# A change to a kernel

A Trainium2 kernel in raw Bass. Each change is traced through the code before it is run; then its result is given, and at the end why.

## The inputs

The reference program's inputs, by name, type and shape:

~~~text
x: float32 [2, 256, 512]
ctx_4096: float32 [2, 512, 512]
g_xattn: float32 [2]
g_ffn: float32 [2]
L0_xattn_Wq: float32 [512, 4096]
L0_xattn_Wk: float32 [512, 1024]
L0_xattn_Wv: float32 [512, 1024]
L0_xattn_Wo: float32 [4096, 512]
L0_xattn_q_norm_w: float32 [128]
L0_xattn_k_norm_w: float32 [128]
L0_ffn_gate_w: float32 [512, 8]
L0_ffn_up_w: float32 [512, 1024]
L0_ffn_down_w: float32 [1024, 512]
L0_ffn_fc1_w: float32 [512, 256]
L0_ffn_fc2_w: float32 [256, 512]
L0_ffn_expert_w: float32 [256, 256]
L0_ffn_ln_gamma: float32 [512]
L0_ffn_ln_beta: float32 [512]
L1_xattn_Wq: float32 [512, 512]
L1_xattn_Wk: float32 [512, 128]
L1_xattn_Wv: float32 [512, 128]
L1_xattn_Wo: float32 [512, 512]
L1_ffn_w_gate: float32 [256, 512]
L1_ffn_s_wgate: float32 [256]
L1_ffn_w_up: float32 [256, 512]
L1_ffn_s_wup: float32 [256]
L1_ffn_w_down: float32 [512, 256]
L1_ffn_s_wdown: float32 [512]
L1_ffn_inv_gate: float32 [512]
L1_ffn_inv_up: float32 [512]
L1_ffn_inv_inter: float32 [256]
~~~

## The kernel

This version passes the check below. Parts that the changes do not touch are left out, as marked.

~~~python
from contextlib import ExitStack
import concourse.bass as bass
from concourse import mybir
fp32 = mybir.dt.float32
f32r = mybir.dt.float32r
bf16 = mybir.dt.bfloat16
ALU = mybir.AluOpType
ACT = mybir.ActivationFunctionType
AX = mybir.AxisListType
P = 128
B, SQ, SC, HID = 2, 256, 512, 512
ROWS = B * SQ
# ... lines 13 to 15 left out
GRP = HEADS // KVH
SKV = SC + SQ
KVT = SKV // P
NKT = B * KVT
LATENT_TILES = [b * KVT + SC // P + i for b in range(B) for i in range(SQ // P)]
CTX_TILES = [b * KVT + i for b in range(B) for i in range(SC // P)]
D1 = HID // HEADS
INT0, LAT, NE = 1024, 256, 8
INT1 = 256
KV1 = KVH * D1
RMS_EPS, LN_EPS, QMAX = 1e-6, 1e-5, 127.0
ROUND = 12582912.0
def f32(ap):
    return ap.bitcast(fp32)
# ... lines 30 to 37 left out
def rsqrt_rows(pool, out, var, add, half, step, base=0):
    pool.tensor_scalar(out, var, add, None, ALU.add).then_inc(step, 1)
    pool.wait_ge(step, base + 1)
    pool.tensor_tensor(out, out, half, ALU.pow).then_inc(step, 1)
# ... lines 42 to 45 left out
def prep(nc, S, ctx, A):
    sb, sem = S.sb_in(ctx), S.sem_in(ctx)
    stage = sb("ctx_stage", [P, KT, B * SC], fp32)
# ... lines 49 to 51 left out
    half = sb("p_half", [P, RT], fp32)
    bank = [S.psum_in(ctx)(f"p_bank{i}", [P, 512], fp32) for i in range(2)]
# ... lines 54 to 57 left out
    with nc.Block() as block:
        @block.sync
        def _(sp):
            sp.dma_start(S.X[:], A.x.rearrange("b (t p) d -> p (b t) d", p=P)).then_inc(x_in, 16)
            S.load_wq(sp, 0)
            for b in range(B):
                sp.dma_start(stage[:, :, b * SC:(b + 1) * SC],
# ... lines 65 to 67 left out
        def _(pool):
# ... lines 69 to 77 left out
            zero = S.zero[:].unsqueeze(1).to_broadcast([P, KT, GRP * D0])
# ... lines 79 to 82 left out
        def _(act):
# ... lines 84 to 87 left out
            for t, tile in enumerate(LATENT_TILES):
                act.wait_ge(tr_done, t + 1)
                act.activation(S.kvH[:, :, tile * P:(tile + 1) * P],
                               bank[t % 2][:].rearrange("p (k n) -> p k n", k=KT), ACT.Copy).then_inc(hi_done, 1)
            for i, tile in enumerate(CTX_TILES):
                act.wait_ge(ctx_in[i // (SC // P)], 16)
# ... lines 94 to 98 left out
        def _(dve):
            dve.wait_ge(x_in, 16)
            layernorm_stats(dve, S.X, stats, mv, stats_done)
            dve.wait_ge(rstd_step, 2)
            for t in range(RT):
                dve.tensor_scalar(xn[:, t, :], S.X[:, t, :], mv[:, t, 0:1], rstd[:, t:t + 1],
                                  ALU.subtract, ALU.mult).then_inc(xn_done, 1)
            for t, tile in enumerate(LATENT_TILES):
                dve.wait_ge(hi_done, t + 1)
                dve.tensor_tensor(S.kvL[:, :, tile * P:(tile + 1) * P],
                                  bank[t % 2][:].rearrange("p (k n) -> p k n", k=KT),
                                  f32(S.kvH[:, :, tile * P:(tile + 1) * P]), ALU.subtract).then_inc(lo_done, 1)
            for i, tile in enumerate(CTX_TILES):
# ... lines 112 to 119 left out
        def _(pe):
            pe.wait_ge(const_done, 4)
            for t in range(RT):
# ... lines 123 to 125 left out
                for k in range(KT):
                    last = pe.transpose(bank[t % 2][:, k * P:(k + 1) * P], xn[:, t, k * P:(k + 1) * P], S.ident[:])
                last.then_inc(tr_done, 1)
def attn0(nc, S, ctx, A):
    sb, sem = S.sb_in(ctx), S.sem_in(ctx)
# ... lines 131 to 146 left out
    negmax, rsum = sb("negmax", [P, 16], fp32), sb("rsum", [P, 16], fp32)
    ps = S.psum_in(ctx)
    score = [ps(f"score{i}", [P, 1024], fp32) for i in range(2)]
    tbank = [ps(f"tbank{i}", [P, 512], fp32) for i in range(2)]
    obank = [ps(f"obank{i}", [P, 512], fp32) for i in range(2)]
    pbank = [score[i // 2][:, (i % 2) * 512:(i % 2 + 1) * 512] for i in range(4)]
    U, CH = 2 * GRP, 3
    order = [("q", 0), ("k", 0), ("k", 1), ("k", 2)]
    for u in range(U):
        if u % 2 == 0 and u // 2 + 1 < GRP:
            order.append(("q", u // 2 + 1))
        if u % 2 == 1 and u >= 3:
            order.append(("r", (u - 3) // 2))
        order += [("p", CH * u + j) for j in range(CH)]
    order.append(("r", GRP - 1))
    at = {name: i for i, name in enumerate(order)}
    TC = len(order)
# ... lines 164 to 170 left out
    pe_s, s_max, s_exp, r_inv = sem("pe_s"), sem("s_max"), sem("s_exp"), sem("r_inv")
# ... lines 172 to 178 left out
    with nc.Block() as block:
# ... lines 180 to 195 left out
        def _(pool):
            def split(hi, lo, stage, arrived, g, done):
                pool.wait_ge(arrived, 16 * g + 16)
                zero = S.zero[:].unsqueeze(1).to_broadcast(list(stage.shape))
# ... lines 200 to 240 left out
        def _(act):
# ... lines 242 to 274 left out
            def exp(g, m):
                act.wait_ge(s_max, 16 * g + m + 1)
                if m >= NP:
                    act.wait_ge(pe_t, TC * g + at["p", CH * (m // 2 - 1) - 1] + 1)
                act.activation(probs[:, m % NP, :], score[m % 2][:, 0:SKV], ACT.Exp, bias=negmax[:, m:m + 1],
                               accum_out=rsum[:, m:m + 1]).then_inc(s_exp, 1)
# ... lines 281 to 323 left out
        def _(dve):
# ... lines 325 to 328 left out
            def sum_squares(g, it):
# ... lines 330 to 332 left out
                dve.tensor_reduce(ss[:, a:a + n], sq[:, it % 3, 0:n], AX.X, ALU.add).then_inc(ss_done, 1)
# ... lines 334 to 336 left out
            def normalise(g, it):
                (rows, n), a = item(it), GRP * it
                dve.wait_ge(rn_done, NIT * g + it + 1)
                dve.tensor_tensor(rows, rows, rn[:, a:a + n].unsqueeze(2).to_broadcast([P, n, D0]),
# ... lines 341 to 345 left out
            def fill_items(g, first):
                for it in range(first, NIT):
# ... lines 348 to 365 left out
            def maximum(g, m):
                dve.wait_ge(pe_s, 16 * g + m + 1)
                dve.tensor_reduce(negmax[:, m:m + 1], score[m % 2][:, 0:SKV], AX.X, ALU.max,
                                  negate=True).then_inc(s_max, 1)
            def reciprocals(g, h):
                dve.wait_ge(s_exp, 16 * g + 4 * h + 4)
# ... lines 372 to 392 left out
            def add_out(g, t):
                dve.wait_ge(pe_wo, RT * g + t + 1)
                dve.scalar_tensor_tensor(S.X[:, t, :], obank[t % 2][:], S.tanh_g[:, 0:1], S.X[:, t, :],
# ... lines 396 to 424 left out
        def _(pe):
            def project_q(g, t):
                if t == 0:
                    pe.wait_ge(wq_split, NS * g + NS)
                cols = slice(LATENT_TILES[t] * P, (LATENT_TILES[t] + 1) * P)
# ... lines 430 to 433 left out
            def project_kv(g):
                pe.wait_ge(wkv_split, NS * g + NS)
                for c in range(NKV):
# ... lines 437 to 440 left out
                    for j in range(2):
                        cols = slice((2 * c + j) * P, (2 * c + j + 1) * P)
# ... lines 443 to 447 left out
            def transposes(g, name, ins):
# ... lines 449 to 451 left out
                for n, block_in in enumerate(ins):
# ... lines 453 to 461 left out
            def transpose_factors(g, h):
                pe.wait_ge(r_inv, GRP * g + h + 1)
                transposes(g, ("r", h), [rsum[:, 4 * h + n:4 * h + n + 1].to_broadcast([P, P]) for n in range(4)])
            def scores(g, u):
# ... lines 466 to 470 left out
                for m in (2 * u, 2 * u + 1):
                    if u:
                        pe.wait_ge(s_exp, 16 * g + m - 1)
                    q = slice(b * SQ + (m % 2) * P, b * SQ + (m % 2 + 1) * P)
                    for k0, n in ((0, 512), (512, 256)):
                        keys = slice(b * SKV + k0, b * SKV + k0 + n)
                        i = mm3(pe, score[m % 2][:, k0:k0 + n], (qTH[:, h, q], qTL[:, h, q]),
                                (kTH[:, keys], kTL[:, keys]), True, True)
                    i.then_inc(pe_s, 1)
            def transpose_probs(g, u, j):
                if j == 0:
                    pe.wait_ge(s_exp, 16 * g + 2 * u + 2)
                transposes(g, ("p", CH * u + j),
                           [probs[:, (2 * u + qt) % NP, (2 * j + kt) * P:(2 * j + kt + 1) * P]
                            for kt in range(2) for qt in range(2)])
            def times_v(g, u, j):
# ... lines 487 to 490 left out
                for kt in range(2):
                    key = b * KVT + 2 * j + kt
                    part = slice(kt * 256, (kt + 1) * 256)
                    i = mm3(pe, obank[h % 2][:, b * SQ:(b + 1) * SQ], (vH[:, key, :], vL[:, key, :]),
                            (ptH[:, c % NPT, part], ptL[:, c % NPT, part]), j == 0 and kt == 0, j == CH - 1 and kt == 1)
# ... lines 496 to 512 left out
            def output(g, t):
# ... lines 514 to 518 left out
                rows = slice(t * P, (t + 1) * P)
                for h in range(GRP):
                    i = mm3(pe, obank[t % 2][:], (oTH[:, h, rows], oTL[:, h, rows]),
# ... lines 522 to 550 left out
def ffn0(nc, S, ctx, A):
    sb, sem, ps = S.sb_in(ctx), S.sem_in(ctx), S.psum_in(ctx)
    NI, NL = INT0 // P, LAT // P
    upH, upL = sb("upH", [P, KT, INT0], f32r), sb("upL", [P, KT, INT0], f32r)
    downH, downL = sb("downH", [P, NI, HID], f32r), sb("downL", [P, NI, HID], f32r)
    fcH, fcL = sb("fcH", [P, KT * LAT], f32r), sb("fcL", [P, KT * LAT], f32r)
    (fc1H, fc1L), (fc2H, fc2L) = (tuple(w[:].rearrange("p (t n) -> p t n", n=n) for w in (fcH, fcL))
                                  for n in (LAT, HID))
    expertH, expertL = sb("expertH", [P, NL, LAT], f32r), sb("expertL", [P, NL, LAT], f32r)
    gateH, gateL = sb("gateH", [P, KT, NE], f32r), sb("gateL", [P, KT, NE], f32r)
    gamma, beta = sb("gamma", [P, HID], fp32), sb("beta", [P, HID], fp32)
    xnTH, xnTL = sb("f_xnTH", [P, KT, ROWS], f32r), sb("f_xnTL", [P, KT, ROWS], f32r)
    y = sb("f_y", [P, RT, HID], fp32)
    xn, relu = y, y
    (hTH, latTH, expTH), (hTL, latTL, expTL) = (
        (m[:, 0:NI * ROWS].rearrange("p (t n) -> p t n", n=ROWS),
         m[:, NI * ROWS:(NI + NL) * ROWS].rearrange("p (t n) -> p t n", n=ROWS),
         m[:, (NI + NL) * ROWS:(NI + 2 * NL) * ROWS].rearrange("p (t n) -> p t n", n=ROWS))
        for m in (kv[:].rearrange("p k n -> p (k n)") for kv in (S.kvH, S.kvL)))
    logits, top, route = sb("f_logits", [P, RT, NE], fp32), sb("f_top", [P, RT, 8], fp32), sb("f_route", [P, RT], fp32)
    stats, mv, rstd = sb("f_stats", [P, RT, 6], fp32), sb("f_mv", [P, RT, 2], fp32), sb("f_rstd", [P, RT], fp32)
    stats2, mv2, rstd2 = sb("f_stats2", [P, RT, 6], fp32), sb("f_mv2", [P, RT, 2], fp32), sb("f_rstd2", [P, RT], fp32)
# ... lines 573 to 579 stand in the diff
    logitsT, logitsT_done, pe_logits = sb("f_logitsT", [NE, ROWS], fp32), sem("logitsT_done"), sem("pe_logits")
    gate_stage = sb("gate_stage", [P, KT, NE], fp32)
    CHUNK = 1024
    wqo_flat, wkv_flat = (w[:].rearrange("p t n -> p (t n)") for w in (S.wqo_stage, S.wkv_stage))
    slots = [wqo_flat[:, 0:CHUNK], wqo_flat[:, CHUNK:2 * CHUNK], wkv_flat[:, 0:CHUNK]]
    quarters = [slice(i * INT0 // 4, (i + 1) * INT0 // 4) for i in range(4)]
    tiles = [slice(i * NI // 4, (i + 1) * NI // 4) for i in range(4)]
    chunks = ([("fc1", A.fc1_w, fc1H, fc1L)]
              + [(f"up{i}", A.up_w[:, quarters[i]], upH[:, :, quarters[i]], upL[:, :, quarters[i]]) for i in range(2)]
              + [("expert", A.expert_w, expertH[:], expertL[:])]
              + [(f"up{i}", A.up_w[:, quarters[i]], upH[:, :, quarters[i]], upL[:, :, quarters[i]]) for i in range(2, 4)]
              + [(f"down{i}", A.down_w[quarters[i], :], downH[:, tiles[i], :], downL[:, tiles[i], :]) for i in range(4)]
              + [("fc2", A.fc2_w, fc2H, fc2L)])
    ready = {c[0]: 2 * i + 2 for i, c in enumerate(chunks)}
    def staged(c):
        t, n = chunks[c][2].shape[1:]
        return slots[c % 3][:, 0:t * n].rearrange("p (t n) -> p t n", t=t)
    stats_done, rstd_step, xn_done, tr_done, xnT_done = sem("f_stats_done"), sem("f_rstd_step"), sem("f_xn_done"), sem("f_tr_done"), sem("f_xnT_done")
    xnT_lo, lat_lo, exp_lo = sem("f_xnT_lo"), sem("lat_lo"), sem("exp_lo")
    pe_up, relu_done, h_done, h_hi, h_lo = sem("pe_up"), sem("relu_done"), sem("h_done"), sem("h_hi"), sem("h_lo")
    pe_gate, logits_done, top_done, route_done = sem("pe_gate"), sem("logits_done"), sem("top_done"), sem("route_done")
    pe_lat, lat_done, pe_exp, exp_done = sem("pe_lat"), sem("lat_done"), sem("pe_exp"), sem("exp_done")
    pe_down, y_copied, pe_fc2, y_done = sem("pe_down"), sem("y_copied"), sem("pe_fc2"), sem("y_done")
    stats2_done, rstd2_step, affine_step = sem("stats2_done"), sem("rstd2_step"), sem("affine_step")
    with nc.Block() as block:
        @block.sync
        def _(sp):
            def load(c):
                if c >= 3:
                    sp.wait_ge(w_split, 2 * (c - 2))
                sp.dma_start(staged(c), chunks[c][1].rearrange("(t p) n -> p t n", p=P)).then_inc(slot_in[c % 3], 16)
            sp.dma_start(gate_stage[:], A.gate_w.rearrange("(t p) n -> p t n", p=P)).then_inc(w_in["gate"], 16)
            for c in range(3):
                load(c)
            sp.dma_start(gamma[:], A.ln_gamma.partition_broadcast(P)).then_inc(w_in["affine"], 16)
            sp.dma_start(beta[:], A.ln_beta.partition_broadcast(P)).then_inc(w_in["affine"], 16)
            for c in range(3, 5):
                load(c)
            for b in range(B):
                sp.wait_ge(k_lo, b + 1)
# ... lines 620 to 626 stand in the diff
                load(c)
            sp.wait_ge(w_split, 2 * len(chunks))
            sp.dma_start(S.wqo_stage[:], A.wq1.rearrange("(t p) n -> p t n", p=P)).then_inc(S.wq1_in, 16)
        @block.gpsimd
        def _(pool):
            def split(stage, hi, lo, done, base):
                zero = S.zero[:].unsqueeze(1).to_broadcast(list(lo.shape))
# ... lines 634 to 641 stand in the diff
            split(gate_stage[:], gateH[:], gateL[:], gate_split, 0)
            for c, (name, _, hi, lo) in enumerate(chunks):
                if name == "fc2":
                    pool.wait_ge(pe_lat, NL)
                pool.wait_ge(slot_in[c % 3], 16 * (c // 3 + 1))
                split(staged(c), hi, lo, w_split, 2 * c)
            for t in range(RT):
                for var, out, done, step in ((mv2, rstd2, stats2_done, rstd2_step),
                                             (S.mv1, S.rstd1, stats3_done, S.rstd1_step)):
                    pool.wait_ge(done, 2 * t + 2)
                    rsqrt_rows(pool, out[:, t:t + 1], var[:, t, 1:2], LN_EPS, S.neg_half[:, 0:1], step, 2 * t)
        @block.vector
        def _(dve):
            layernorm_stats(dve, S.X, stats, mv, stats_done)
            dve.wait_ge(rstd_step, 2)
            for t in range(RT):
                dve.tensor_scalar(xn[:, t, :], S.X[:, t, :], mv[:, t, 0:1], rstd[:, t:t + 1],
                                  ALU.subtract, ALU.mult).then_inc(xn_done, 1)
            for b in range(B):
                dve.wait_ge(k_hi, b + 1)
                dve.tensor_tensor(S.part[b][:, 1, :], bank[4 + b][:], f32(S.part[b][:, 0, :]),
                                  ALU.subtract).then_inc(k_lo, 1)
            for t in range(RT):
                dve.wait_ge(xnT_done, t + 1)
                dve.tensor_tensor(xnTL[:, :, t * P:(t + 1) * P], bank[t % 2][:].rearrange("p (k n) -> p k n", k=KT),
                                  f32(xnTH[:, :, t * P:(t + 1) * P]), ALU.subtract).then_inc(xnT_lo, 1)
            for i in range(NL):
                dve.wait_ge(lat_done, i + 1)
                dve.tensor_tensor(latTL[:, i, :], bank[i][:], f32(latTH[:, i, :]), ALU.subtract).then_inc(lat_lo, 1)
# ... lines 671 to 678 left out
            for i in range(NI):
# ... lines 680 to 683 left out
                if i == 1:
                    for e in range(NL):
                        dve.wait_ge(exp_done, e + 1)
                        dve.tensor_tensor(expTL[:, e, :], bank[6 + e][:], f32(expTH[:, e, :]), ALU.subtract).then_inc(exp_lo, 1)
# ... lines 688 to 694 left out
            for t in range(RT):
                dve.wait_ge(pe_fc2, t + 1)
                dve.wait_ge(y_copied, t + 1)
                dve.scalar_tensor_tensor(y[:, t, :], bank[4 + t][:], route[:, t:t + 1], y[:, t, :],
# ... lines 699 to 709 left out
                dve.scalar_tensor_tensor(S.X[:, t, :], y[:, t, :], S.tanh_g[:, 2:3], S.X[:, t, :],
                                         ALU.mult, ALU.add).then_inc(affine_step, 1)
                dve.wait_ge(affine_step, 3 * t + 3)
                tile_stats(S.X[:, t, :], stats[:, t, :], S.mv1[:, t, :], stats3_done, 2 * t)
        @block.scalar
        def _(act):
            for b in range(B):
                act.wait_ge(pe_k, b + 1)
                act.activation(S.part[b][:, 0, :], bank[4 + b][:], ACT.Copy).then_inc(k_hi, 1)
            for c in range(2):
                act.wait_ge(pe_v, c + 1)
                act.activation(S.v_rows[:, 4 * c:4 * c + 4, :], bank[6 + c][:].rearrange("p (t n) -> p t n", t=4),
                               ACT.Copy).then_inc(v_done, 1)
            for t in range(RT):
                act.wait_ge(tr_done, t + 1)
                act.activation(xnTH[:, :, t * P:(t + 1) * P], bank[t % 2][:].rearrange("p (k n) -> p k n", k=KT),
                               ACT.Copy).then_inc(xnT_done, 1)
            act.wait_ge(pe_gate, 1)
            act.activation(logitsT[:], bank[2][0:NE, :], ACT.Copy).then_inc(logitsT_done, 1)
            for i in range(NL):
                act.wait_ge(pe_lat, i + 1)
                act.activation(latTH[:, i, :], bank[i][:], ACT.Copy).then_inc(lat_done, 1)
            act.wait_ge(pe_logits, 1)
            act.activation(logits[:].rearrange("p t n -> p (t n)"), bank[3][:, 0:RT * NE], ACT.Copy).then_inc(logits_done, 1)
# ... lines 734 to 736 left out
            for i in range(NI):
# ... lines 738 to 740 left out
                act.activation(relu[:, i % RT, :], bank[4 + i % 2][:], ACT.Relu).then_inc(relu_done, 1)
                if i:
                    h_hi_part(i - 1)
                if i == 1:
                    for e in range(NL):
                        act.wait_ge(pe_exp, e + 1)
                        act.activation(expTH[:, e, :], bank[6 + e][:], ACT.Copy).then_inc(exp_done, 1)
            h_hi_part(NI - 1)
            for t in range(RT):
# ... lines 750 to 752 left out
                act.activation(y[:, t, :], bank[t][:], ACT.Copy).then_inc(y_copied, 1)
        @block.tensor
        def _(pe):
            pe.wait_ge(S.wkv1_split, 2)
            for b in range(B):
                cols = slice(b * SKV, b * SKV + SC)
                for k in range(KT):
                    i = mm3(pe, bank[4 + b][:], (S.wkvH[:, k, 0:KV1], S.wkvL[:, k, 0:KV1]),
                            (S.kvH[:, k, cols], S.kvL[:, k, cols]), k == 0, k == KT - 1)
                i.then_inc(pe_k, 1)
            for c in range(2):
                for j in range(4):
                    tile = CTX_TILES[4 * c + j]
                    cols = slice(tile * P, (tile + 1) * P)
                    for k in range(KT):
                        i = mm3(pe, bank[6 + c][:, j * KV1:(j + 1) * KV1], (S.kvH[:, k, cols], S.kvL[:, k, cols]),
                                (S.wkvH[:, k, KV1:2 * KV1], S.wkvL[:, k, KV1:2 * KV1]), k == 0, k == KT - 1)
                i.then_inc(pe_v, 1)
            for t in range(RT):
# ... lines 772 to 774 left out
                for k in range(KT):
                    i = pe.transpose(bank[t % 2][:, k * P:(k + 1) * P], xn[:, t, k * P:(k + 1) * P], S.ident[:])
# ... lines 777 to 779 left out
            for k in range(KT):
                i = mm3(pe, bank[2][0:NE, :], (gateH[:, k, :], gateL[:, k, :]), (xnTH[:, k, :], xnTL[:, k, :]),
# ... lines 782 to 784 left out
            def from_xn(out, wH, wL, j):
                cols = slice(j * P, (j + 1) * P)
# ... lines 787 to 789 left out
            for j in range(NL):
                from_xn(bank[j][:], fc1H, fc1L, j).then_inc(pe_lat, 1)
            pe.wait_ge(logitsT_done, 1)
            for t in range(RT):
                i = pe.transpose(bank[3][:, t * NE:(t + 1) * NE], logitsT[:, t * P:(t + 1) * P], S.ident[0:NE, 0:NE])
            i.then_inc(pe_logits, 1)
            pe.wait_ge(k_lo, B)
            def up_tile(j):
# ... lines 798 to 801 left out
                from_xn(bank[4 + j % 2][:], upH, upL, j).then_inc(pe_up, 1)
# ... lines 803 to 807 left out
            for j in range(NL):
                cols = slice(j * P, (j + 1) * P)
                for k in range(NL):
                    i = mm3(pe, bank[6 + j][:], (expertH[:, k, cols], expertL[:, k, cols]),
# ... lines 812 to 818 left out
            for t in range(RT):
                rows = slice(t * P, (t + 1) * P)
                for k in range(NI):
# ... lines 822 to 825 left out
                    i = mm3(pe, bank[t][:], (hTH[:, k, rows], hTL[:, k, rows]), (downH[:, k, :], downL[:, k, :]),
# ... lines 827 to 830 left out
                for k in range(NL):
                    i = mm3(pe, bank[4 + t][:], (expTH[:, k, rows], expTL[:, k, rows]), (fc2H[:, k, :], fc2L[:, k, :]),
                            k == 0, k == NL - 1)
                i.then_inc(pe_fc2, 1)
class Ffn1:
    def __init__(self, nc, S, ctx, A, free):
        sb, sem = S.sb_in(ctx), S.sem_in(ctx)
        self.S, self.A, self.free = S, A, free
# ... lines 839 to 860 left out
        S = self.S
        return ([(S.wqo_stage[:, k, :], self.wguH[:, k, :], self.wguL[:, k, :]) for k in range(KT)]
                + [(self.wdn_stage[:, k, :], self.wdnH[:, k, :], self.wdnL[:, k, :]) for k in range(INT1 // P)])
    def loads(self, sp):
        A, S = self.A, self.S
        for half, src in enumerate((A.w_gateT, A.w_upT)):
            sp.dma_start(S.wqo_stage[:, :, half * INT1:(half + 1) * INT1],
# ... lines 868 to 880 left out
    def sync(self, sp):
        for t in range(RT):
            sp.wait_ge(self.out_ready, t + 1)
            sp.dma_start(self.A.out.rearrange("b (t p) d -> p (b t) d", p=P)[:, t, :],
                         self.S.X[:, t, :]).then_inc(self.stored, 16)
# ... lines 886 to 892 left out
    def vector(self, dve, add_out, x_add):
        S, free = self.S, self.free
        q, gate, up = free.q, free.gate, free.up
        def statistics(t):
            add_out(t)
            dve.wait_ge(x_add, t + 1)
            dve.bn_stats(self.stats[:, t, :], S.X[:, t, :]).then_inc(self.stats_done, 1)
            dve.wait_ge(self.stats_done, 2 * t + 1)
            dve.bn_aggr(self.mv[:, t, :], self.stats[:, t, :]).then_inc(self.stats_done, 1)
        def layernorm(t):
            dve.wait_ge(self.rstd_step, 2 * t + 2)
            dve.tensor_scalar(self.xb[:, t, :], S.X[:, t, :], self.mv[:, t, 0:1], self.rstd[:, t:t + 1],
                              ALU.subtract, ALU.mult).then_inc(self.xb_done, 1)
        def quantise(rows, scale, inv, step, done, base):
            n = rows.shape[1]
            dve.tensor_reduce(scale, rows, AX.X, ALU.max, apply_absolute_value=True).then_inc(step, 1)
# ... lines 909 to 913 left out
            for i in range(n):
                dve.tensor_scalar(rows[:, i, :], rows[:, i, :], inv[:, i:i + 1], ROUND, ALU.mult, ALU.add).then_inc(step, 1)
            dve.wait_ge(step, base + 3 + n)
            dve.tensor_scalar(rows, rows, ROUND + QMAX, ROUND - QMAX, ALU.min, ALU.max).then_inc(done, 1)
# ... lines 918 to 920 left out
        def gate_up(t):
            dve.wait_ge(self.pe_gu, 2 * t + 2)
            bank = free.obank[t % 2]
            dve.scalar_tensor_tensor(gate[:, t, :], bank[:, 0:INT1], self.scale[:, t, 0:1], self.s_gate[:],
                                     ALU.mult, ALU.mult).then_inc(self.gate_done, 1)
            dve.scalar_tensor_tensor(up[:, t, :], bank[:, INT1:2 * INT1], self.scale[:, t, 1:2], self.s_up[:],
# ... lines 927 to 946 left out
    def gpsimd(self, pool):
        S, free = self.S, self.free
# ... lines 949 to 951 left out
        def weights(t):
            pool.wait_ge(self.xb_done, t + 1)
            for i, w in enumerate((self.inv_gate, self.inv_up)):
# ... lines 955 to 964 left out
        def output(t):
            pool.wait_ge(self.tmp_done, t + 1)
            pool.tensor_tensor(S.X[:, t, :], S.X[:, t, :], free.tmp[:, t, :], ALU.add).then_inc(self.out_ready, 1)
        pool.wait_ge(self.vec_in, 6 * 16)
        pool.tensor_tensor(self.s_down[:], self.s_down[:], S.tanh_g[:, 3:4].to_broadcast([P, HID]),
                           ALU.mult).then_inc(self.gated, 1)
        self.stagger(((rsqrt, 0), (weights, 1), (weights2, 4), (output, 5), (swiglu, 3)))
    def scalar(self, act):
# ... lines 973 to 976 left out
        def copy_qT(t):
            for i in range(2):
                act.wait_ge(self.pe_qT, 2 * t + i + 1)
                act.activation(free.qT[:, i, :, t * P:(t + 1) * P], free.score[i][:].rearrange("p (k n) -> p k n", k=KT),
                               ACT.Copy, bias=-ROUND).then_inc(self.qT_done, 1)
        def copy_q2T(t):
            act.wait_ge(self.pe_q2T, t + 1)
            act.activation(self.q2T[:, :, t * P:(t + 1) * P], free.score[t % 2][:, 0:INT1].rearrange("p (k n) -> p k n", n=P),
                           ACT.Copy, bias=-ROUND).then_inc(self.q2T_done, 1)
        self.stagger(((exp, 3), (copy_qT, 2), (copy_q2T, 4)))
    def tensor(self, pe):
        S, free = self.S, self.free
        def transpose_q(t):
            pe.wait_ge(self.q_done, t + 1)
            for i in range(2):
# ... lines 992 to 995 left out
                for k in range(KT):
                    x = pe.transpose(free.score[i][:, k * P:(k + 1) * P], free.q[:, t, i, k * P:(k + 1) * P], S.ident[:])
                x.then_inc(self.pe_qT, 1)
        def gate_up(t):
            if t >= 2:
                pe.wait_ge(self.up_done, t - 1)
            for i in range(2):
                pe.wait_ge(self.qT_done, 2 * t + i + 1)
                cols = slice(i * INT1, (i + 1) * INT1)
# ... lines 1005 to 1009 left out
        def transpose_q2(t):
# ... lines 1011 to 1014 left out
            for k in range(INT1 // P):
                x = pe.transpose(free.score[t % 2][:, k * P:(k + 1) * P], self.q2[:, t, k * P:(k + 1) * P], S.ident[:])
            x.then_inc(self.pe_q2T, 1)
        def down(t):
            pe.wait_ge(self.q2T_done, t + 1)
            for k in range(INT1 // P):
                for w in (self.wdnH, self.wdnL):
                    x = pe.matmul(free.halves[t], self.q2T[:, k, t * P:(t + 1) * P], w[:, k, :],
                                  start=k == 0 and w is self.wdnH, stop=k == INT1 // P - 1 and w is self.wdnL)
            x.then_inc(self.pe_down, 1)
        pe.wait_ge(self.w_lo, len(self.w_pieces()))
        self.stagger(((transpose_q, 2), (gate_up, 2), (transpose_q2, 4), (down, 4)))
def attn1(nc, S, ctx, A):
    sb, sem, ps = S.sb_in(ctx), S.sem_in(ctx), S.psum_in(ctx)
    SCT = SC // P
    wq = S.wqo_stage
    wo = sb("a_wo", [P, KT, HID], fp32)
    part, kS, v_rows = S.part, S.kS, S.v_rows
    qS = sb("a_qS", [P, 2, GRP, ROWS], f32r)
    VW = 32
    vcol = sb("a_vcol", [P, 2, B * SCT, VW], fp32)
    NE_ = 2 * GRP
    expo = sb("a_exp", [P, NE_, SCT * SQ], fp32)
    o_rows, oT = sb("a_o_rows", [P, RT, HID], fp32), sb("a_oT", [P, KT, ROWS], fp32)
# ... lines 1039 to 1045 stand in the diff
    halves = [scoreT[i // 2][:, (i % 2) * 512:(i % 2 + 1) * 512] for i in range(4)]
    q_dram = nc.dram_tensor("q_scratch", (2, HID, ROWS), fp32, kind="Internal").ap()
    wo_in = sem("a_wo_in")
    zeroed, ones_set = sem("a_zeroed"), sem("a_ones_set")
    xn_done, tr_done, xnT_done = sem("a_xn_done"), sem("a_tr_done"), sem("a_xnT_done")
    pe_q, q_hi, q_lo = sem("a_pe_q"), sem("a_q_hi"), sem("a_q_lo")
    q_out = [sem(f"a_q_out{i}") for i in range(2)]
    stack_in = S.stack_in
    win = sem("a_win")
    pe_s, s_max, ident_set = sem("a_pe_s"), sem("a_s_max"), sem("a_ident_set")
    pe_sT, s_exp, pe_pv = (sem(f"a_{n}") for n in ("pe_sT", "s_exp", "pe_pv"))
    o_copied, pe_oT, o_step = sem("a_o_copied"), sem("a_pe_oT"), sem("a_o_step")
    pe_t, oT_done, pe_wo, x_add = sem("a_pe_t"), sem("a_oT_done"), sem("a_pe_wo"), sem("a_x_add")
    U = 2 * GRP
    NU = 2 * U
# ... lines 1061 to 1067 stand in the diff
        turn(0, True, False)
        with eng.Fori(1, TURNS - 1) as i:
            turn(i, False, False)
        turn(TURNS - 1, False, True)
    free = Shared()
    free.q, free.qT, free.tmp = expo[:, 0:RT, :].rearrange("p t (i n) -> p t i n", i=2), qS, o_rows
    free.score, free.obank, free.halves = score, obank, halves
    free.gate, free.up = (oT[:, 2 * i:2 * i + 2, :].rearrange("p k n -> p (k n)").rearrange("p (t n) -> p t n", t=RT)
                          for i in range(2))
    free.wguH, free.wguL = (m[:].rearrange("p k n -> p (k n)")[:, 0:KT * 2 * INT1]
                            .rearrange("p (k n) -> p k n", k=KT) for m in (S.kvH, S.kvL))
    ffn = Ffn1(nc, S, ctx, A, free)
    with nc.Block() as block:
# ... lines 1081 to 1090 stand in the diff
                sp.wait_ge(q_lo, t + 1)
                for r in range(2):
                    sp.dma_start(q_dram[r, t * P:(t + 1) * P, :], f32(part[t % 2][:, r, :])).then_inc(q_out[t % 2], 16)
                if t == 0:
                    sp.wait_ge(q_out[0], 32)
                    load_q(0, 0)
                    load_q(1, 1)
            for stored in q_out:
                sp.wait_ge(stored, 32 * NQ // 2)
            ffn.loads(sp)
            with sp.Fori(1, TURNS) as i:
                for s in range(2):
                    sp.wait_ge(pe_sT, NU * i - U + U * s)
                    S.load_k(sp, 2 * i + s, s)
                    load_q(2 * i + s, s)
            ffn.sync(sp)
        @block.gpsimd
# ... lines 1108 to 1115 stand in the diff
        def _(act):
            for t in range(RT):
                act.wait_ge(tr_done, t + 1)
                act.activation(xnT[:, :, t * P:(t + 1) * P], score[t % 2][:].rearrange("p (k n) -> p k n", k=KT),
                               ACT.Copy).then_inc(xnT_done, 1)
            for t in range(NQ):
                act.wait_ge(pe_q, t + 1)
                if t >= 2:
                    act.wait_ge(q_out[t % 2], 32)
                act.activation(part[t % 2][:, 0, :], halves[t], ACT.Copy, scale=float(D1) ** -0.5).then_inc(q_hi, 1)
            def copy_o(r, c):
                act.wait_ge(pe_pv, r + 1)
                act.activation(o_quad[:, c, :], obank[c][:, 0:SQ], ACT.Copy).then_inc(o_copied, 1)
            def turn(i, first, last):
                for v in range(NU):
                    n, r = NU * i + v, QUADS * i + v // GRP
                    if v % GRP == 2 and (not first or v >= GRP):
                        copy_o(r - 1, (v // GRP - 1) % 2)
                    act.wait_ge(pe_sT, n + 1)
                    if v % GRP == 0 and (not first or v >= NE_):
                        act.wait_ge(pe_pv, r - 1)
                    act.activation(expo[:, v % NE_, :], scoreT[v % 2][:], ACT.Exp).then_inc(s_exp, 1)
# ... lines 1138 to 1140 left out
            copy_o(QUADS * TURNS - 1, 1)
            for t in range(RT):
                act.wait_ge(pe_t, t + 1)
                act.activation(oT[:, :, t * P:(t + 1) * P], score[t % 2][:].rearrange("p (k n) -> p k n", k=KT),
                               ACT.Copy).then_inc(oT_done, 1)
            ffn.scalar(act)
        @block.vector
        def _(dve):
            dve.tensor_copy(ident_r[:], S.ident[:]).then_inc(ident_set, 1)
            dve.wait_ge(S.rstd1_step, 2 * RT)
            for t in range(RT):
                dve.tensor_scalar(xn[:, t, :], S.X[:, t, :], S.mv1[:, t, 0:1], S.rstd1[:, t:t + 1],
                                  ALU.subtract, ALU.mult).then_inc(xn_done, 1)
            for t in range(NQ):
                dve.wait_ge(q_hi, t + 1)
                dve.scalar_tensor_tensor(part[t % 2][:, 1, :], halves[t], float(D1) ** -0.5, f32(part[t % 2][:, 0, :]),
                                         ALU.mult, ALU.subtract).then_inc(q_lo, 1)
            def window(g, s):
                dve.tensor_copy(vcol[:, s, :, 0:D1], v_rows[:, :, bass.ds(g * D1, D1)]).then_inc(win, 1)
# ... lines 1160 to 1174 stand in the diff
                    if v == 12 and not last:
                        dve.wait_ge(pe_pv, QUADS * i + 2)
                        window(2 * i + 2, 0)
                    if last and v < len(ffn.w_pieces()):
                        ffn.split_lo(dve, v)
            def finish_quad(i, r, w):
                b, g = w % 2, 2 * i + w // 2
                heads = obank[w % 2][:, SQ:2 * SQ].rearrange("p (t h d) -> p t h d", t=2, h=GRP)
                dve.wait_ge(pe_oT, r + 1)
                dve.reciprocal(o_inv[:, w % 2], heads[:, :, :, D1]).then_inc(o_step, 1)
                dve.wait_ge(o_step, 2 * r + 1)
                dve.tensor_tensor(
                    o_rows[:, 2 * b:2 * b + 2, bass.ds(g * GRP * D1, GRP * D1)].rearrange("p t (h d) -> p t h d", d=D1),
                    heads[:, :, :, 0:D1], o_inv[:, w % 2].unsqueeze(3).to_broadcast([P, 2, GRP, D1]), ALU.mult).then_inc(o_step, 1)
            dve.wait_ge(ones_set, 1)
            window(0, 0)
# ... lines 1191 to 1197 stand in the diff
                                         ALU.mult, ALU.add).then_inc(x_add, 1)
            ffn.vector(dve, add_out, x_add)
        @block.tensor
        def _(pe):
            for t in range(RT):
                pe.wait_ge(xn_done, t + 1)
                if t >= 2:
                    pe.wait_ge(xnT_done, t - 1)
                for k in range(KT):
                    i = pe.transpose(score[t % 2][:, k * P:(k + 1) * P], xn[:, t, k * P:(k + 1) * P], S.ident[:])
                i.then_inc(tr_done, 1)
            pe.wait_ge(xnT_done, RT)
            pe.wait_ge(S.wq1_in, 16)
            for t in range(NQ):
                for k in range(KT):
                    i = pe.matmul(halves[t], wq[:, k, t * P:(t + 1) * P], xnT[:, k, :], start=k == 0, stop=k == KT - 1)
                i.then_inc(pe_q, 1)
            def scores(n, v, i):
                s, b, j = unit(v)
                if v % U == 0:
                    pe.wait_ge(stack_in[s], STACK * i + STACK)
# ... lines 1219 to 1243 stand in the diff
                    pe.wait_ge(win, 2 * i + s + 1)
                if not first or w >= 2:
                    pe.wait_ge(o_step, 2 * r - 2)
                pe.wait_ge(s_exp, GRP * r + GRP)
                for kt in range(SCT):
                    for j in range(GRP):
                        x = pe.matmul(obank[w % 2][VW * j:VW * (j + 1), 0:SQ], vcol[:, s, b * SCT + kt, :],
                                      expo[:, (GRP * w + j) % NE_, kt * SQ:(kt + 1) * SQ],
                                      start=kt == 0, stop=kt == SCT - 1)
                x.then_inc(pe_pv, 1)
            def transpose_o(r, c):
                pe.wait_ge(o_copied, r + 1)
                for t in range(2):
                    x = pe.transpose(obank[c][:, SQ + t * P:SQ + (t + 1) * P], o_quad[:, c, t * P:(t + 1) * P], S.ident[:])
                x.then_inc(pe_oT, 1)
            def turn(i, first, last):
                for v in range(NU):
# ... lines 1261 to 1276 stand in the diff
            for t in range(RT):
                if t >= 2:
                    pe.wait_ge(oT_done, t - 1)
                for k in range(KT):
                    x = pe.transpose(score[t % 2][:, k * P:(k + 1) * P], o_rows[:, t, k * P:(k + 1) * P], S.ident[:])
                x.then_inc(pe_t, 1)
            pe.wait_ge(wo_in, 16)
            for t in range(RT):
                pe.wait_ge(oT_done, t + 1)
                for k in range(KT):
                    x = pe.matmul(halves[t], oT[:, k, t * P:(t + 1) * P], wo[:, k, :], start=k == 0, stop=k == KT - 1)
                x.then_inc(pe_wo, 1)
            ffn.tensor(pe)
def flamingo(nc, A):
    outer = ExitStack()
    S = Shared()
    with outer:
        S.sb_in = lambda c: lambda name, shape, dt: c.enter_context(nc.sbuf_tensor(name, shape, dt))
        S.psum_in = lambda c: lambda name, shape, dt: c.enter_context(nc.psum_tensor(name, shape, dt))
        S.sem_in = lambda c: lambda name: outer.enter_context(nc.semaphore(name))
        sb, sem = S.sb_in(outer), S.sem_in(outer)
        S.X = sb("x_rows", [P, RT, HID], fp32)
        S.ident = sb("ident", [P, P], fp32)
        S.neg_half = sb("neg_half", [P, 8], fp32)
        S.zero = sb("zero", [P, 1], fp32)
        S.tanh_g = sb("tanh_g", [P, 4], fp32)
        S.wqk = sb("wqk", [P, 1], fp32)
        S.kvH, S.kvL = sb("kvT_hi", [P, KT, NKT * P], f32r), sb("kvT_lo", [P, KT, NKT * P], f32r)
        with ExitStack() as stages:
            ssb = S.sb_in(stages)
            S.wqo_stage = ssb("wqo_stage", [P, KT, GRP * D0], fp32)
            S.wkv_stage = ssb("wkv_stage", [P, KT, 2 * D0], fp32)
            S.wq_in, S.wkv_in, S.wo_in = sem("wq_in"), sem("wkv_in"), sem("wo_in")
            wq_v = A.wq0.rearrange("(t p) n -> p t n", p=P)
            wkv_v = A.wkv0.rearrange("(t p) n -> p t n", p=P)
            wo_v = A.wo0.rearrange("(h p) n -> p h n", p=P)
            S.load_wq = lambda sp, g: sp.dma_start(S.wqo_stage[:], wq_v[:, :, bass.ds(g * GRP * D0, GRP * D0)]).then_inc(S.wq_in, 16)
            S.load_wkv = lambda sp, g: sp.dma_start(S.wkv_stage[:], wkv_v[:, :, bass.ds(g * 2 * D0, 2 * D0)]).then_inc(S.wkv_in, 16)
            S.load_wo = lambda sp, g: sp.dma_start(S.wqo_stage[:], wo_v[:, bass.ds(g * GRP, GRP), :]).then_inc(S.wo_in, 16)
            S.wkvH, S.wkvL = ssb("wkvH", [P, KT, 2 * D0], f32r), ssb("wkvL", [P, KT, 2 * D0], f32r)
            S.wkv1_in, S.wkv1_split, S.wq1_in = sem("wkv1_in"), sem("wkv1_split"), sem("wq1_in")
            S.wq_split = sem("wq_split")
            with ExitStack() as queries:
                S.wqH, S.wqL = (S.sb_in(queries)(f"wq{part}", [P, KT, GRP * D0], f32r) for part in "HL")
                for phase in (prep, attn0):
                    with ExitStack() as c:
                        phase(nc, S, c, A)
            S.part = [ssb(f"part{i}", [P, 2, 512], f32r) for i in range(2)]
            S.v_rows, S.kS = ssb("v_rows", [P, B * (SC // P), KV1], fp32), ssb("kS", [P, 2, B * SC], f32r)
            S.mv1, S.rstd1 = ssb("mv1", [P, RT, 2], fp32), ssb("rstd1", [P, RT], fp32)
# ... lines 1327 to 1333 stand in the diff
            for phase in (ffn0, attn1):
                with ExitStack() as c:
                    phase(nc, S, c, A)
_DIRECT = {'x': 'x', 'g_xattn': 'g_xattn', 'g_ffn': 'g_ffn', 'L0_xattn_Wq': 'wq0', 'L0_xattn_Wo': 'wo0',
           'L0_xattn_q_norm_w': 'q_norm_w', 'L0_xattn_k_norm_w': 'k_norm_w', 'L0_ffn_gate_w': 'gate_w',
           'L0_ffn_up_w': 'up_w', 'L0_ffn_down_w': 'down_w', 'L0_ffn_fc1_w': 'fc1_w', 'L0_ffn_fc2_w': 'fc2_w',
           'L0_ffn_expert_w': 'expert_w', 'L0_ffn_ln_gamma': 'ln_gamma', 'L0_ffn_ln_beta': 'ln_beta',
           'L1_xattn_Wq': 'wq1', 'L1_xattn_Wo': 'wo1', 'L1_ffn_s_wgate': 's_wgate', 'L1_ffn_s_wup': 's_wup',
           'L1_ffn_s_wdown': 's_wdown', 'L1_ffn_inv_gate': 'inv_gate', 'L1_ffn_inv_up': 'inv_up',
           'L1_ffn_inv_inter': 'inv_inter'}
def kernel(**inputs):
    import numpy as _np
    import concourse.bacc as _bacc
    from concourse import mybir as _mybir
    from concourse.bass_utils import run_bass_kernel_spmd as _run
    a = {name: _np.asarray(v) for name, v in inputs.items()}
    laid = {short: a[name] for name, short in _DIRECT.items()}
    laid['ctxT'] = a['ctx_4096'].transpose(0, 2, 1)
    laid['wkv0'] = _np.concatenate([a['L0_xattn_Wk'].reshape(HID, KVH, D0), a['L0_xattn_Wv'].reshape(HID, KVH, D0)],
# ... lines 1353 to 1362 left out
    A.__dict__['out'] = nc.dram_tensor("out_x", (B, SQ, HID), _mybir.dt.float32, kind="ExternalOutput").ap()
# ... lines 1364 to 1366 left out
~~~

## The check

Each version is built for the chip and then run in the instruction-level simulator with its race detector on. The run must end, and the outputs must be finite and agree with the reference within bounds. A version can fail by a data race, a semaphore race, a deadlock, NaN or inf, wrong values, a read of memory that it has not written, or a refusal by the build. The simulator fills memory that was never written with NaN and refuses most reads of bytes that still belong to an earlier tile.

## Change 1, to the kernel above

~~~diff
--- before.py
+++ after.py
@@ -573,7 +573,7 @@
     bank = [ps(f"f_bank{i}", [P, 512], fp32) for i in range(8)]
     pe_k, k_hi, k_lo = sem("pe_k"), sem("k_hi"), sem("k_lo")
     pe_v, v_done = sem("pe_v"), sem("v_rows_done")
-    k_zeroed, stats3_done = sem("k_zeroed"), sem("stats3_done")
+    stats3_done = sem("stats3_done")
     w_in = {n: sem(f"{n}_in") for n in ("gate", "affine")}
     slot_in = [sem(f"w_slot_in{i}") for i in range(3)]
     gate_split, w_split = sem("gate_split"), sem("w_split")
@@ -620,7 +620,6 @@
                 for r in range(2):
                     sp.dma_start(S.k_dram[r, :, b * SC:(b + 1) * SC], f32(S.part[b][:, r, :])).then_inc(S.k_out, 16)
             sp.wait_ge(S.k_out, 64)
-            sp.wait_ge(k_zeroed, 1)
             for s in range(2):
                 S.load_k(sp, s, s)
             for c in range(5, len(chunks)):
@@ -634,8 +633,6 @@
                 pool.tensor_tensor(hi, stage, zero, ALU.add).then_inc(done, 1)
                 pool.wait_ge(done, base + 1)
                 pool.tensor_tensor(lo, stage, f32(hi), ALU.subtract).then_inc(done, 1)
-            pool.memset(f32(S.kS[64:P, :, :]), 0.0).then_inc(k_zeroed, 1)
-            pool.wait_ge(k_zeroed, 1)
             pool.wait_ge(stats_done, 2 * RT)
             rsqrt_rows(pool, rstd[:], mv[:, :, 1], LN_EPS, S.neg_half[:, 0:RT], rstd_step)
             pool.wait_ge(w_in["gate"], 16)
@@ -1039,7 +1036,8 @@
     xn, xnT = o_rows, oT
     ident_r = sb("a_ident_r", [P, P], f32r)
     o_quad, o_inv = sb("a_o_quad", [P, 2, SQ], fp32), sb("a_o_inv", [P, 2, 2, GRP], fp32)
-    negmax = sb("a_negmax", [P, 4], f32r)
+    MB = 4
+    negmax = sb("a_negmax", [P, 2 * MB], f32r)
     score = [ps(f"a_score{i}", [P, 512], fp32) for i in range(2)]
     scoreT = [ps(f"a_scoreT{i}", [P, 1024], fp32) for i in range(2)]
     obank = [ps(f"a_obank{i}", [P, 512], fp32) for i in range(2)]
@@ -1061,7 +1059,9 @@
     QUADS = NU // GRP
     TURNS = KVH // 2
     NQ = KT
-    STACK = 8 * 16
+    STACK = 16 * 16
+    H = P // 2
+    low, high = slice(0, H), slice(H, P)
     def unit(v):
         return v % NU // U, v % U // GRP, v % GRP
     def turns(eng, turn):
@@ -1081,10 +1081,9 @@
         @block.sync
         def _(sp):
             sp.dma_start(wo[:], A.wo1.rearrange("(t p) n -> p t n", p=P)).then_inc(wo_in, 16)
-            sp.wait_ge(zeroed, 2)
             def load_q(g, s):
-                for n in range(4):
-                    heads = q_dram[n // 2].rearrange("(h d) n -> d h n", d=D1)
+                for n in range(8):
+                    heads = q_dram[n // 2 % 2].rearrange("(h d) n -> d h n", d=D1)
                     sp.dma_start(f32(qS[D1 * n:D1 * (n + 1), s, :, :]),
                                  heads[:, bass.ds(g * GRP, GRP), :]).then_inc(stack_in[s], 16)
             for t in range(NQ):
@@ -1108,8 +1107,6 @@
         def _(pool):
             pool.memset(vcol[:], 0.0).then_inc(zeroed, 1)
             pool.wait_ge(zeroed, 1)
-            pool.memset(f32(qS[64:P, :, :, :]), 0.0).then_inc(zeroed, 1)
-            pool.wait_ge(zeroed, 2)
             pool.memset(vcol[:, :, :, D1:D1 + 1], 1.0).then_inc(ones_set, 1)
             ffn.gpsimd(pool)
         @block.scalar
@@ -1160,15 +1157,15 @@
             def maxima(n, v):
                 for t in range(2):
                     dve.wait_ge(pe_s, 2 * n + t + 1)
-                    dve.tensor_reduce(negmax[:, 2 * (v % 2) + t:2 * (v % 2) + t + 1], score[t][:], AX.X, ALU.max,
+                    dve.tensor_reduce(negmax[:, 2 * (v % MB) + t:2 * (v % MB) + t + 1], score[t][:], AX.X, ALU.max,
                                       negate=True).then_inc(s_max, 1)
             def turn(i, first, last):
                 for v in range(NU):
                     n, r = NU * i + v, QUADS * i + v // GRP
                     if not (last and v == NU - 1):
                         maxima(n + 1, (v + 1) % NU)
-                    if v % GRP == 3 and (not first or v >= GRP):
-                        finish_quad(i, r - 1, v // GRP - 1)
+                    if v % GRP == 0 and (not first or v >= 2 * GRP):
+                        finish_quad(i, r - 2, v // GRP - 2)
                     if v == 4 and not first:
                         dve.wait_ge(pe_pv, QUADS * i)
                         window(2 * i + 1, 1)
@@ -1191,7 +1188,8 @@
             window(1, 1)
             maxima(0, 0)
             turns(dve, turn)
-            finish_quad(TURNS - 1, QUADS * TURNS - 1, QUADS - 1)
+            for w in (QUADS - 2, QUADS - 1):
+                finish_quad(TURNS - 1, QUADS * (TURNS - 1) + w, w)
             def add_out(t):
                 dve.wait_ge(pe_wo, t + 1)
                 dve.scalar_tensor_tensor(S.X[:, t, :], halves[t], S.tanh_g[:, 1:2], S.X[:, t, :],
@@ -1219,25 +1217,32 @@
                 for t in range(2):
                     if not (isinstance(n, int) and n == 0):
                         pe.wait_ge(s_max, 2 * n + t - 1)
-                    q = b * SQ + t * P
-                    pe.matmul(score[t][:], qS[:, s, j, q:q + P], kS[:, s, b * SC:(b + 1) * SC],
+                    q, rows = b * SQ + t * P, (low, high)[t]
+                    pe.matmul(score[t][:], qS[rows, s, j, q:q + P], kS[rows, s, b * SC:(b + 1) * SC],
                               start=True, stop=True).then_inc(pe_s, 1)
+            def add_maxima(v, order, stop):
+                for t in range(2):
+                    m = negmax[:, 2 * (v % MB) + t:2 * (v % MB) + t + 1]
+                    for half, rows in enumerate((low, high)):
+                        bank = scoreT[v % 2][:, 512 * order[half]:512 * (order[half] + 1)]
+                        q = t * P + H * half
+                        x = pe.matmul(bank.rearrange("p (k q) -> p k q", k=2)[:, :, q:q + H],
+                                      m[rows].to_broadcast([H, P]), ident_r[rows, rows].unsqueeze(1).to_broadcast([H, 2, H]),
+                                      start=False, stop=stop and t == 1)
+                return x
             def scores_T(n, v, first):
                 s, b, j = unit(v)
                 if not first or v >= 2:
                     pe.wait_ge(s_exp, n - 1)
+                for k in range(2):
+                    for half, rows in enumerate((low, high)):
+                        key = b * SC + (2 * half + k) * P
+                        pe.matmul(scoreT[v % 2][:, 512 * half + k * SQ:512 * half + (k + 1) * SQ], kS[rows, s, key:key + P],
+                                  qS[rows, s, j, b * SQ:(b + 1) * SQ], start=k == 0, stop=False)
                 pe.wait_ge(s_max, 2 * n + 2)
-                for kt in range(0, SCT, 2):
-                    bank = scoreT[v % 2][:, kt * SQ:(kt + 2) * SQ]
-                    for t in range(2):
-                        pe.matmul(bank.rearrange("p (k q) -> p k q", k=2)[:, :, t * P:(t + 1) * P],
-                                  negmax[:, 2 * (v % 2) + t:2 * (v % 2) + t + 1].to_broadcast([P, P]),
-                                  ident_r[:].unsqueeze(1).to_broadcast([P, 2, P]), start=t == 0, stop=False)
-                    for k in range(2):
-                        key = b * SC + (kt + k) * P
-                        x = pe.matmul(bank[:, k * SQ:(k + 1) * SQ], kS[:, s, key:key + P],
-                                      qS[:, s, j, b * SQ:(b + 1) * SQ], start=False, stop=k == 1)
-                x.then_inc(pe_sT, 1)
+                add_maxima(v, (0, 1), False)
+            def finish_T(v):
+                add_maxima(v, (1, 0), True).then_inc(pe_sT, 1)
             def times_v(r, w, i, first):
                 s, b = w // 2, w % 2
                 if b == 0:
@@ -1261,16 +1266,20 @@
                     n, r = NU * i + v, QUADS * i + v // GRP
                     if not (last and v == NU - 1):
                         scores(n + 1, (v + 1) % NU, i if v < NU - 1 else i + 1)
+                    if not first or v >= 1:
+                        finish_T((v - 1) % NU)
                     scores_T(n, v, first)
                     if not first or v >= GRP:
-                        if v % GRP == 1:
+                        if v % GRP == 2:
                             times_v(r - 1, (v // GRP - 1) % QUADS, i if v >= GRP else i - 1, first)
-                        if v % GRP == 2:
+                        if v % GRP == 3:
                             transpose_o(r - 1, (v // GRP - 1) % 2)
             pe.wait_ge(q_lo, NQ)
             pe.wait_ge(ident_set, 1)
             scores(0, 0, 0)
             turns(pe, turn)
+            pe.wait_ge(s_exp, NU * TURNS - 1)
+            finish_T(NU - 1)
             times_v(QUADS * TURNS - 1, QUADS - 1, TURNS - 1, False)
             transpose_o(QUADS * TURNS - 1, 1)
             pe.wait_ge(o_step, 2 * QUADS * TURNS)
@@ -1327,7 +1336,7 @@
             S.k_dram = nc.dram_tensor("k_scratch", (2, KV1, B * SC), fp32, kind="Internal").ap()
             S.k_out, S.rstd1_step, S.stack_in = sem("k_out"), sem("rstd1_step"), [sem(f"stack_in{i}") for i in range(2)]
             def load_k(sp, g, s):
-                for n in range(4):
+                for n in range(8):
                     sp.dma_start(f32(S.kS[D1 * n:D1 * (n + 1), s, :]),
                                  S.k_dram[n % 2, bass.ds(g * D1, D1), :]).then_inc(S.stack_in[s], 16)
             S.load_k = load_k
~~~

### Trace

1. Hunks in order.
 - `k_zeroed` is dropped: its definition, the wait in `sp`, and the memset of `kS[64:P]`.
 - `negmax` grows from `[P, 4]` to `[P, 2 * MB]`, with `MB = 4`.
 - `STACK` becomes `16 * 16`, and `H`, `low`, `high` appear.
 - `load_q` makes 8 loads into `qS`, and the `zeroed` 2 wait goes.
 - The memset of `qS[64:P]` goes.
 - `maxima` uses slot `v % MB`; `finish_quad` moves to `v % GRP == 0` with quad r-2, and the tail finishes two quads.
 - `scores` and `scores_T` use 64-row halves; `add_maxima` and `finish_T` are new and move `pe_sT`.
 - `times_v` and `transpose_o` shift one unit later, and a tail wait plus `finish_T` are added.
 - `load_k` makes 8 loads.

2. Constants. `KV1` columns fill the 128 output partitions of `bank[4 + b][:]`, and the old four blocks end where the memset began at 64. So D1 = 16, KVH = 8, GRP = 4, U = 8, NU = 16, QUADS = 4, TURNS = 4 and SCT = 4.

3. Are all rows of `kS` and `qS` written without the memsets? `S.kS[D1 * n:D1 * (n + 1), s, :]` for n in 0..7 covers rows 0 to 127, and `qS` likewise. Block n takes K part `n % 2` and Q part `n // 2 % 2`. Rows 0-63 therefore hold hi·hi, hi·lo, lo·hi and lo·lo, and rows 64-127 repeat them. `k_dram` is still gated by `sp.wait_ge(S.k_out, 64)`. The removed `zeroed` wait ordered only the removed memset, and `vcol` keeps `pool.wait_ge(zeroed, 1)` before the ones. Closed.

4. Does `stack_in` still count right? Eight K loads and eight Q loads of 16 each give 256 per turn, which is `STACK`. The wait is `STACK * i + STACK`. Reloads come only after `pe.wait_ge` for the old turn has passed, because `sp` waits `pe_sT` for that turn's units: `NU * i - U + U * s`. For i = 1, s = 0 that is 8, the finish of v = 7, issued in PE trip 8. PE needs the reload at trip 15 (`scores(n + 1, 0, i + 1)`). For s = 1 the value is 16, given at trip 0 of turn 1, and it is needed at trip 7. No cycle, and no read of `kS` or `qS` follows the increment that frees them.

5. Are the half-array operands legal? `qS[rows, ...]` and `kS[rows, ...]` both start at 0 or at 64 with K = 64. `m[rows]` and `ident_r[rows, rows]` start together too. The Trainium skill's TensorE page allows row starts of 0/32/64/96 that match the operands. Outputs begin at partition 0 with at most 512 fp32 columns in one bank. It does not say anything against float32r on a 64-row tile.

6. Are the values in `scoreT` right? With `start=k == 0`, the low half writes columns 0:256 of bank 0 and clears that bank's bits, and k = 1 overwrites 256:512 on clear bits. The high half does the same in bank 1 with key tiles 2 and 3 (`2 * half + k`). Column order kt*256 is kept.
 `add_maxima`: the low rows give `m[c]` at columns t*128+c for c in 0..63, and the high rows give 64..127. Order (0,1) puts low in bank 0 and high in bank 1; order (1,0) puts low in bank 1 and high in bank 0. Each bank gets all four query pieces once, on both k, with bits set, so they accumulate. A query receives one shift for every key. No start touches the bank in between: `scores` starts in the score banks, `scores_T` in the other scoreT, `times_v` in obank.

7. Do two row tiles write one bank at once? The PSUM page of the Trainium skill warns that TensorE writes from different row tiles into one bank × quadrant collide.
 In `scores`, low goes to `score[0]` and high to `score[1]`. In `scores_T` and the first `add_maxima`, low stays on bank 0 and high on bank 1. The swap comes in `finish_T`, a trip later. Between them trip v issues `scores(n + 1)`: 512 columns on low, then 512 on high. A low write to bank 1 follows the low score matmul, while the high `add_maxima` (128 columns) was ahead of the high score matmul. Starts and ends are monotone per the TensorE page, and 512 columns outlast 128.
 The last turn omits `scores` at v = 15, but v = 14 ends with `times_v`, full-row matmuls. After v = 15 come `transpose_o` and `pe.wait_ge(s_exp, NU * TURNS - 1)`. Every swap has a separator; the separation is by time in the steady trips, so this is the riskiest place.

8. Is a `negmax` slot overwritten early? `maxima(n+1)` reuses the slot of unit n-3. It waits `pe_s` for `scores(n+1)`, issued in PE trip n. `finish_T(n-3)` was issued in trip n-2, and PE matmuls complete in order. For n+1 = 5, slot 1 was last read by `finish_T(1)` in trip 2, and `scores(5)` is in trip 4. Two slots would fail; four suffice. `scores_T` waits `s_max` 2n+2 before the first read.

9. `scoreT` reuse: `scores_T(n)` waits `s_exp` n-1, so exp(n-2) has read that tile. ACT's exp(n-1) waits `pe_sT` n, given by `finish_T(n-1)` issued just before in the same trip. No cycle: `finish_T` waits on nothing itself.

10. Shifted quad work. `times_v(r-1)` at v%4 = 2 needs `s_exp` 4r, exp of unit n-3. ACT's `copy_o(r-1)` at v%4 = 2 precedes exp(n) and waits `pe_pv` r; PE trip n needs only exp(n-2). `transpose_o` in trip n+1 needs that copy, while `scores_T` there needs exp(n-1). All available.
 `expo` reuse waits `pe_pv` r-1; `times_v(r-2)` was issued in the previous block.

11. `finish_quad(r-2)` on DVE at v%4 = 0 waits `pe_oT` r-1, from the previous block's v%4 = 3. PE `times_v(r')` waits `o_step` 2r'-2, quads up to r'-2, which DVE finishes at block r' v = 0, before PE needs it in block r'+1. So the obank and `o_inv` slots are freed in time.
 Indices: at v = 0 of turn 1, w = -2 gives b = 0 and g = 2i-1 = 1; at v = 4, w = -1 gives b = 1 and g = 1. Both are right. The first turn finishes quads 0 and 1; turn 3 reaches 13; the tail does 14 and 15. `o_step` totals 32, matching the PE wait.

12. Windows: at v = 4, `pe_pv` 4i comes from PE trip 2, and at v = 12, `pe_pv` 4i+2 comes from trip 10. DVE has needed nothing later than `scores(v+1)` from PE by then. No cycle.

13. Tail: `s_exp` 63 needs exp(62), whose ACT trip needs `times_v(14)` (PE v = 14) and `finish_T(62)` (PE v = 15). Both are ahead. `finish_T(63)` then feeds exp(63), and `times_v(15)` waits 64. It drains.

14. Weighing. Coverage, counts, bits, slots and cross-engine waits all close. The riskiest new access is `finish_T`'s swap of row tile within a bank, closed by the `scores(n + 1, ...)` call placed before `finish_T((v - 1) % NU)` and, at the end, by `transpose_o`. The remaining doubt is that timing separation and the legality of float32r on 64 rows. The forecast is a pass.

Verdict before the run: it passes the check (chance of passing: 77 in 100).

### Result

The version failed with a data race.

~~~text
PsumBankConflict: PSUM bank conflict (core 0): PE WRITE(a_scoreT0) and the earlier PE WRITE(a_scoreT0) both use PSUM bank 3, partitions 0-31, and nothing orders them: the earlier instruction is PE instruction #5424 and engine PE is only synchronized with PE instructions through #5416. PSUM collision: two Tensor Engine matmuls from different row tiles (stationary operands at SBUF partitions 64 and 0, tiling mode 64x128) write the same PSUM bank quadrant (partitions 0-127 and 0-127) without ordering. The PE array runs different row tiles of one tiling mode concurrently; on trn2 this is NRT error 1004 (PSUM_COLLISION) at 4 or more fp32 columns per matmul and silently wrong sums at 1-2 columns.
Prior Instruction I-5267 :  PE Matmult out=[dt.float32@a_scoreT0_set+704:[[1024, 128], [256, 2], [1, 64]]] in=[dt.float32r@a_ident_r_set+8256:[[128, 64], [0, 2], [1, 64]], dt.float32r@a_negmax_set+513:[[8, 64], [0, 128]]] start_tensor_calc=False stop_tensor_calc=False tile_size=(64, 128) tile_position=(64, 0) 
Current Instruction I-5272 :  PE Matmult out=[dt.float32@a_scoreT0_set+512:[[1024, 128], [256, 2], [1, 64]]] in=[dt.float32r@a_ident_r_set:[[128, 64], [0, 2], [1, 64]], dt.float32r@a_negmax_set:[[8, 64], [0, 128]]] start_tensor_calc=False stop_tensor_calc=False tile_size=(64, 128) tile_position=(0, 0) 
~~~

## Trying a fix

Step 7 saw this swap but closed it by time. Offset 704 is bank 1, query 192, with the high rows of `negmax`: the last matmul of `add_maxima(v, (0, 1), False)`. Offset 512 with the low rows is the first of `finish_T`, into that bank. Between them stand only the two `scores` matmuls, and their `s_max` waits reach back to the preceding `scores` call. After that call come four key matmuls and four maxima matmuls, exactly the eight from #5416 to #5424. Row tiles run concurrently, so a 512-column matmul between them orders nothing. The tail has the same slip: `s_exp` 63 proves only `finish_T(62)`. A repair can make every `finish_T` wait for its own unit's first maxima; a semaphore on their last matmul serves both places.

~~~diff
--- before.py
+++ after.py
@@ -1038,4 +1038,5 @@
     o_quad, o_inv = sb("a_o_quad", [P, 2, SQ], fp32), sb("a_o_inv", [P, 2, 2, GRP], fp32)
     MB = 4
+    pe_half = sem("a_pe_half")
     negmax = sb("a_negmax", [P, 2 * MB], f32r)
     score = [ps(f"a_score{i}", [P, 512], fp32) for i in range(2)]
@@ -1241,6 +1242,7 @@
                                   qS[rows, s, j, b * SQ:(b + 1) * SQ], start=k == 0, stop=False)
                 pe.wait_ge(s_max, 2 * n + 2)
-                add_maxima(v, (0, 1), False)
-            def finish_T(v):
+                add_maxima(v, (0, 1), False).then_inc(pe_half, 1)
+            def finish_T(v, done):
+                pe.wait_ge(pe_half, done)
                 add_maxima(v, (1, 0), True).then_inc(pe_sT, 1)
             def times_v(r, w, i, first):
@@ -1268,5 +1270,5 @@
                         scores(n + 1, (v + 1) % NU, i if v < NU - 1 else i + 1)
                     if not first or v >= 1:
-                        finish_T((v - 1) % NU)
+                        finish_T((v - 1) % NU, n)
                     scores_T(n, v, first)
                     if not first or v >= GRP:
@@ -1280,5 +1282,5 @@
             turns(pe, turn)
             pe.wait_ge(s_exp, NU * TURNS - 1)
-            finish_T(NU - 1)
+            finish_T(NU - 1, NU * TURNS)
             times_v(QUADS * TURNS - 1, QUADS - 1, TURNS - 1, False)
             transpose_o(QUADS * TURNS - 1, 1)
~~~

Before `finish_T` of unit n-1, exactly n increments have been issued, so waiting for n covers both banks, given in-order matmul completion; the tail waits for 64. The increments precede their waits on PE, so no cycle arises. The new semaphore replaces the removed `k_zeroed` in number. Reuse of `scoreT` is already ordered through `pe_sT` and `s_exp`. A second fault hidden behind this one is the main risk, and a pass is likely. Chance of passing: 86 in 100.

The patched version passed the check.

The run confirms that ordering each `finish_T` after its own unit's first maxima clears the report, and that the wait causes no deadlock; the patched version was not run on a chip. The patch cures the fault and keeps the 64-row halves. It gives up letting the swapped matmuls queue behind unfinished first ones. The tail wait, `finish_T(NU - 1, NU * TURNS)`, was not tested alone, so its need is not proven.

## Why change 1 failed

The PSUM page of the Trainium skill states the deciding rule, and the message repeats it: TensorE writes from different row tiles must not meet in one bank × quadrant at the same time, and software must supply the synchronisation. Before the change, the score and maximum matmuls here used all 128 rows, so no two row tiles met. Harm on a chip is unclear: the 512-column low-row score matmul queued between may keep the pair apart in time.

The trace in hindsight. Step 7 is the false one. It found the right lines and the right warning, then closed with "Starts and ends are monotone per the TensorE page, and 512 columns outlast 128" and "Every swap has a separator". Monotone starts and ends do not forbid overlap: the same page says that matmuls of different row groups run concurrently. A duration is not an ordering, and the step itself admitted that "the separation is by time in the steady trips".

The printed code showed the gap. The first `add_maxima` call raised no semaphore, and step 9 even noted that "`finish_T` waits on nothing itself", but used this only to rule out a cycle. Step 14 repeated the closure: it called the swap "closed by the `scores(n + 1, ...)` call", which orders nothing between the two passes. None of the cross-engine waits that it counted as closed reaches the first maxima before `finish_T` starts. The patched version supplies the missing order with a semaphore that PE raises and PE waits for.

To carry over. When a change splits matmuls into row tiles, list every PSUM bank and quadrant that two different row tiles of one tiling mode write, and require between the two writes a semaphore wait that implies the earlier one has finished, or an explicit drain. PE queue order or the length of a matmul in between does not supply that order.
